# A change to a kernel

A Trainium2 kernel in raw Bass. Each change is traced through the code before it is run; then its result is given, and at the end why.

## The inputs

The reference program's inputs, by name, type and shape:

~~~text
L0_attn_x: float32 [4, 1024, 128]
L0_attn_Wq: float32 [128, 128]
L0_attn_bq: float32 [128]
L0_attn_Wk: float32 [128, 128]
L0_attn_bk: float32 [128]
L0_attn_Wv: float32 [128, 128]
L0_attn_bv: float32 [128]
L0_attn_Wo: float32 [128, 128]
L0_attn_bo: float32 [128]
L0_attn_rel_key: float32 [256, 8]
L0_ffn_w1_w: float32 [512, 128]
L0_ffn_w1_s: float32 [512]
L0_ffn_w2_w: float32 [512, 128]
L0_ffn_w2_s: float32 [512]
L0_ffn_h1_w: float32 [512, 512]
L0_ffn_h1_s: float32 [512]
L0_ffn_h2_w: float32 [512, 512]
L0_ffn_h2_s: float32 [512]
L0_ffn_w3_w: float32 [128, 512]
L0_ffn_w3_s: float32 [128]
~~~

## The kernel

This version passes the check below. Parts that the changes do not touch are left out, as marked.

~~~python
import concourse.bass as bass
from concourse import mybir
from contextlib import ExitStack
F32 = mybir.dt.float32
F32R = mybir.dt.float32r
BF16 = mybir.dt.bfloat16
ALU = mybir.AluOpType
ACT = mybir.ActivationFunctionType
AX = mybir.AxisListType
B, S, E = 4, 1024, 128
HD, H = 8, 16
P = 256
HID = 512
TOK = B * S
BLK = 128
NB = S // BLK
HG = 4
UNITS = B * H // HG
PARTS = 3
ROWS = PARTS * PARTS * HD
KROWS = 96
EPS = 1e-5
SCALE = float(HD) ** -0.5
# ... lines 24 to 28 left out
SLOTS = 4
PBUFS = 3
NG = len(GROUPS)
STEPS = NG * HG
RCH = 16
CHUNKS = 2 * BLK // RCH
HALF = CHUNKS // 2
QB = HG * NB
BG = H // HG
DROW = B * H * S
DVROW = B * H * 32
KINDS = 3
BIASCOLS = QB * KINDS * BLK
FC = 512
NC = S // FC
NT = FC // 128
NZ = 4
HC = HID // 128
def is_first(u):
    return isinstance(u, int) and u == 0
def ap(handle, offset, dims):
    return bass.AP(handle, offset, dims)
# ... lines 51 to 57 left out
def attention_ffn(nc, x, Wq, bq, Wk, bk, Wv, bv, Wo, bo, rel, w1, s1, w2, s2, h1, sh1, h2, sh2, w3, s3, out):
    with ExitStack() as ctx:
        ctx.enter_context(nc.allow_non_contiguous_dma(reason="small parameters"))
        build(nc, ctx, x, Wq, bq, Wk, bk, Wv, bv, Wo, bo, rel, w1, s1, w2, s2, h1, sh1, h2, sh2, w3, s3, out)
def build(nc, ctx, x, Wq, bq, Wk, bk, Wv, bv, Wo, bo, rel, w1, s1, w2, s2, h1, sh1, h2, sh2, w3, s3, out):
    def sb(name, shape, dt=F32, where=ctx):
        return where.enter_context(nc.sbuf_tensor(name, shape, dt))
    def ps(name, shape, where=ctx):
        return where.enter_context(nc.psum_tensor(name, shape, F32))
    def sem(name):
        return ctx.enter_context(nc.semaphore(name))
    q_dram = nc.dram_tensor("q_dram", [PARTS, HD, B * H, S], BF16, kind="Internal")
    k_dram = nc.dram_tensor("k_dram", [HD, PARTS, B * H, S], BF16, kind="Internal")
    m_dram = nc.dram_tensor("m_dram", [PARTS, B * H, S], BF16, kind="Internal")
    v_dram = nc.dram_tensor("v_dram", [128, NB, B * H, 32], F32, kind="Internal")
    g_dram = nc.dram_tensor("g_dram", [HD, PARTS, P], BF16, kind="Internal")
    gx_dram = nc.dram_tensor("gx_dram", [HD, 2], F32, kind="Internal")
# ... lines 75 to 83 stand in the diff
    bv_b = sb("bv_b", [128, NB, 128], F32, one)
    rel_t = sb("rel_t", [HD, P], F32, one)
    rel_s = sb("rel_s", [HD, P], F32, one)
    rel_r = sb("rel_r", [HD, P], F32, one)
    rel_p = sb("rel_p", [HD, PARTS, P], BF16, one)
    gx = sb("gx", [HD, 2], F32, one)
    g_ext = sb("g_ext", [128, 2], F32, one)
    hmask = sb("hmask", [128, H], F32, one)
    x_all = sb("x_all", [128, TOK], F32, one)
    xh = sb("xh", [128, NB, 128], F32, one)
    stats = sb("stats", [128, NB, 6], F32, one)
    mv = sb("mv", [128, NB, 2], F32, one)
    var_e, std, rstd, nmr = (sb(n, [128, NB], F32, one) for n in ("var_e", "std", "rstd", "nmr"))
    xT = sb("xT", [128, S], F32, one)
    qf, kf, q_rest, k_rest = (sb(n, [128, S], F32, one) for n in ("qf", "kf", "q_rest", "k_rest"))
    q_parts, k_parts = (sb(n, [128, PARTS, S], BF16, one) for n in ("q_parts", "k_parts"))
    q_pos = sb("q_pos", [128, S], F32, one)
    k_ext = sb("k_ext", [128, 2], F32, one)
    k_sel = sb("k_sel", [128, 2, H], F32, one)
    m_neg, m_rest = (sb(n, [H, S], F32, one) for n in ("m_neg", "m_rest"))
    m_parts = sb("m_parts", [H, PARTS, S], BF16, one)
    v_st = sb("v_st", [128, NB, H, 32], F32, one)
    pone = ExitStack()
    p_tr, p_q, p_k, p_v = (ps(n, [128, S], pone) for n in ("p_tr", "p_q", "p_k", "p_v"))
    s_alone = sem("s_alone")
    s_par = sem("s_par")
    s_gs = sem("s_gs")
    s_gst = sem("s_gst")
    s_gld = sem("s_gld")
    s_rw = sem("s_rw")
    s_pool = sem("s_pool")
# ... lines 115 to 122 left out
    s_kx = sem("s_kx")
    s_sel = sem("s_sel")
    s_hi = sem("s_hi")
    s_rest = sem("s_rest")
    s_mid = sem("s_mid")
    s_low = sem("s_low")
    s_pos = sem("s_pos")
    s_u = sem("s_u")
    s_mneg = sem("s_mneg")
    s_mhi = sem("s_mhi")
# ... lines 133 to 138 stand in the diff
        body(0, True, False)
# ... lines 140 to 145 stand in the diff
            def tokens(b):
                sp.dma_start(x_all[:, b * S:(b + 1) * S].rearrange("p (t e) -> p t e", e=E),
                             ap(x.tensor, b * (S * E), [[E, 128], [128 * E, NB], [1, E]])).then_inc(s_xin, 16)
            tokens(0)
            for dst, src in ((wq_sb[:, :], Wq), (wk_sb[:, :], Wk), (wv_sb[:, :], Wv),
                             (bq_c[:, :], bq.rearrange("(p a) -> p a", a=1)),
                             (bk_c[:, :], bk.rearrange("(p a) -> p a", a=1)),
                             (r0_c[:, :], ap(rel.tensor, 0, [[0, H], [1, HD], [1, 1]])),
                             (bv_b[:, :, :], ap(bv.tensor, 0, [[0, 128], [0, NB], [1, 128]])),
                             (rel_t[:, :], ap(rel.tensor, 0, [[1, HD], [HD, P]]))):
                sp.dma_start(dst, src).then_inc(s_par, 16)
            sp.wait_ge(s_gs, 8)
            sp.dma_start(g_dram.ap(), rel_p[:, :, :]).then_inc(s_gst, 16)
# ... lines 159 to 165 stand in the diff
            for b in range(1, B):
                sp.wait_ge(s_xin, b * 16)
                tokens(b)
            sp.wait_ge(s_rw, 32)
            def shift(b):
                sp.wait_ge(s_mr, b * 2 + 2)
                sp.dma_start(ap(m_dram, b * (H * S), [[S, H], [DROW, PARTS], [1, S]]), m_parts[:, :, :]).then_inc(s_mst, 16)
            def batch(b, first, last):
                if not first:
                    shift(b - 1)
                for part, made in enumerate((s_hi, s_mid, s_low)):
                    sp.wait_ge(made, b * 2 + 2)
                    sp.dma_start(ap(q_dram, part * (HD * DROW) + b * (H * S), [[S, H], [DROW, HD], [1, S]]),
                                 q_parts[:, part, :]).then_inc(s_qst, 16)
                    sp.dma_start(ap(k_dram, part * DROW + b * (H * S), [[S, H], [PARTS * DROW, HD], [1, S]]),
                                 k_parts[:, part, :]).then_inc(s_kst, 16)
                    if part == 1:
                        sp.wait_ge(s_vst, b + 1)
# ... lines 184 to 230 stand in the diff
                dve.wait_ge(s_xin, b * 16 + 16)
                for t in range(NB):
                    last = nc.vector.bn_stats(stats[:, t, :], tile(t))
                last.then_inc(s_ln, 1)
                wait_alone(dve, s_ln, b * LNS + 1, s_alone)
                for t in range(NB):
                    last = nc.vector.bn_aggr(mv[:, t, :], stats[:, t, :])
                last.then_inc(s_ln, 1)
                dve.wait_ge(s_ln, b * LNS + 2)
                nc.vector.tensor_scalar(var_e[:, :], mv[:, :, 1], EPS, None, ALU.add).then_inc(s_ln, 1)
# ... lines 241 to 248 left out
                for t in range(NB):
                    last = nc.vector.tensor_scalar(xh[:, t, :], tile(t), rstd[:, t:t + 1], nmr[:, t:t + 1],
                                                   ALU.mult, ALU.add)
                last.then_inc(s_xh, 1)
            def shift_rest(b):
                dve.wait_ge(s_mhi, b * 2 + 1)
                nc.vector.tensor_tensor(m_rest[:, :], m_neg[:, :], m_parts[:, 0, :], ALU.subtract).then_inc(s_mr, 1)
            def shift_low(b):
                dve.wait_ge(s_mhi, b * 2 + 2)
                nc.vector.tensor_tensor(m_parts[:, 2, :], m_rest[:, :], m_parts[:, 1, :], ALU.subtract).then_inc(s_mr, 1)
            def batch(b, first, last_batch):
                if not last_batch:
# ... lines 261 to 264 left out
                nc.vector.tensor_reduce(out=k_ext[:, 0:1], in_=kf[:, :], op=ALU.max, axis=AX.X).then_inc(s_kx, 1)
                nc.vector.tensor_reduce(out=k_ext[:, 1:2], in_=kf[:, :], op=ALU.min, axis=AX.X).then_inc(s_kx, 1)
                dve.wait_ge(s_kx, b * KX + 2)
                nc.vector.tensor_tensor(k_ext[:, :], k_ext[:, :], g_ext[:, :], ALU.add).then_inc(s_kx, 1)
                dve.wait_ge(s_kx, b * KX + 3)
                nc.vector.tensor_tensor(k_ext[:, 0:1], k_ext[:, 0:1], k_ext[:, 1:2], ALU.subtract).then_inc(s_kx, 1)
# ... lines 271 to 273 left out
                for e in range(2):
                    last = nc.vector.tensor_scalar(k_sel[:, e, :], hmask[:, :], k_ext[:, e:e + 1], None, ALU.mult)
                last.then_inc(s_sel, 1)
                dve.wait_ge(s_hi, b * 2 + 1)
                nc.vector.tensor_tensor(q_rest[:, :], qf[:, :], q_parts[:, 0, :], ALU.subtract).then_inc(s_rest, 1)
                dve.wait_ge(s_hi, b * 2 + 2)
                nc.vector.tensor_tensor(k_rest[:, :], kf[:, :], k_parts[:, 0, :], ALU.subtract).then_inc(s_rest, 1)
                dve.wait_ge(s_v, b + 1)
                if not first:
                    dve.wait_ge(s_vout, b * 16)
                nc.vector.tensor_tensor(v_st[:, :, :, 0:HD], p_v[:, :].rearrange("p (n h d) -> p n h d", n=NB, h=H),
                                        bv_b[:, :, :].rearrange("p n (h d) -> p n h d", h=H), ALU.add).then_inc(s_vst, 1)
                if not first:
                    shift_low(b - 1)
                dve.wait_ge(s_mid, b * 2 + 1)
                nc.vector.tensor_tensor(q_parts[:, 2, :], q_rest[:, :], q_parts[:, 1, :], ALU.subtract).then_inc(s_low, 1)
# ... lines 290 to 302 stand in the diff
            def transposed(b, first):
                if not first:
                    act.wait_ge(s_v, b)
                for j in range(2):
                    act.wait_ge(s_tr, b * 2 + j + 1)
                    nc.scalar.activation(xT[:, j * 512:(j + 1) * 512], p_tr[:, j * 512:(j + 1) * 512],
                                         ACT.Identity).then_inc(s_xT, 1)
            def shift_mid(b):
# ... lines 311 to 316 stand in the diff
                    act.wait_ge(s_u, b * 2)
# ... lines 318 to 325 stand in the diff
                act.wait_ge(s_qf, b + 1)
                nc.scalar.activation(q_parts[:, 0, :], qf[:, :], ACT.Identity).then_inc(s_hi, 1)
                act.wait_ge(s_kf, b + 1)
                nc.scalar.activation(k_parts[:, 0, :], kf[:, :], ACT.Identity).then_inc(s_hi, 1)
                nc.scalar.activation(q_pos[:, :], qf[:, :], ACT.Relu).then_inc(s_pos, 1)
                if not first:
                    shift_mid(b - 1)
                if not last_batch:
                    transposed(b + 1, False)
                act.wait_ge(s_rest, b * 2 + 1)
                nc.scalar.activation(q_parts[:, 1, :], q_rest[:, :], ACT.Identity).then_inc(s_mid, 1)
                act.wait_ge(s_rest, b * 2 + 2)
                nc.scalar.activation(k_parts[:, 1, :], k_rest[:, :], ACT.Identity).then_inc(s_mid, 1)
                for j in range(2):
                    act.wait_ge(s_u, b * 2 + j + 1)
                    nc.scalar.activation(m_neg[:, j * 512:(j + 1) * 512], p_tr[0:H, j * 512:(j + 1) * 512],
                                         ACT.Identity, scale=-1.0).then_inc(s_mneg, 1)
                act.wait_ge(s_mneg, b * 2 + 2)
                if not first:
                    act.wait_ge(s_mst, b * 16)
# ... lines 346 to 357 stand in the diff
                    pe.wait_ge(s_xT, 2)
                elif not first:
                    pe.wait_ge(s_mneg, b * 2 - 2)
                for t in range(NB):
                    last = nc.tensor.transpose(p_tr[:, t * 128:(t + 1) * 128], xh[:, t, :], ident[:, :])
                    if t % 4 == 3:
                        last.then_inc(s_tr, 1)
            def project_qk(b, first):
                pe.wait_ge(s_xT, b * 2 + 2)
# ... lines 367 to 373 left out
            def project_v(b, first):
                if not first:
                    pe.wait_ge(s_vst, b)
                for t in range(NB):
# ... lines 378 to 380 left out
            def bound(b):
                pe.wait_ge(s_sel, b + 1)
                pe.wait_ge(s_pos, b + 1)
                for j in range(2):
                    c = slice(j * 512, (j + 1) * 512)
                    nc.tensor.matmul(p_tr[0:H, c], k_sel[:, 0, :], q_pos[:, c], start=True, stop=False)
                    nc.tensor.matmul(p_tr[0:H, c], k_sel[:, 1, :], qf[:, c], start=False, stop=True).then_inc(s_u, 1)
            def batch(b, first, last_batch):
                if not last_batch:
                    transposes(b + 1, False)
                    project_qk(b + 1, False)
                bound(b)
# ... lines 393 to 405 stand in the diff
    o_rcp = sb("o_rcp", [128, QB], F32, two)
    ptwo = ExitStack()
    p_s = [ps(f"p_s{p}", [128, TCOLS], ptwo) for p in range(SLOTS)]
# ... lines 409 to 417 stand in the diff
    t_pv = sem("t_pv")
    t_bmm = sem("t_bmm")
    t_bev = sem("t_bev")
    t_beva = sem("t_beva")
    t_far = sem("t_far")
    t_near = sem("t_near")
    t_oraw = sem("t_oraw")
    t_otr = sem("t_otr")
    t_rcp = sem("t_rcp")
# ... lines 427 to 430 left out
    ADDS = sum(HG for g in range(NG) if any(i - j < KINDS for j, i, _ in GROUPS[g]))
    CH_STEP = [4,5,8,9,12,13,16,17,20,21,24,25,28,29,32,33]
    NDVE = CHUNKS - len(ACT_CH)
    def dve_count(c):
        return sum(1 for k in range(c + 1) if k not in ACT_CH)
    def act_count(c):
        return sum(1 for k in range(c + 1) if k in ACT_CH)
# ... lines 438 to 441 left out
        for j, i, n in GROUPS[g]:
            got.append((j, i, n, col))
            col += n * BLK
        return got
    def term_pieces(g):
        return [(j, i - j, min(KINDS - (i - j), n), col) for j, i, n, col in pieces(g) if i - j < KINDS]
    def bias_q(buf, kind, c):
        r = (c % HALF) * RCH
        return bias[buf][:, 0:BIASCOLS].rearrange("p (q k r) -> p k q r", k=KINDS, r=BLK)[:, kind, :, r:r + RCH]
# ... lines 451 to 470 stand in the diff
                    load_qk(i * 2 + p + 2, p)
                    sp.wait_ge(t_pv, i * (2 * NG) + (p + 1) * NG)
                    load_v(i * 2 + p + 2, p)
        @block.gpsimd
        def _(pool):
            def masks(n, buf, c):
                r = c * RCH
                wait_alone(pool, t_bev, n[0], t_alone)
                nc.gpsimd.affine_select(out=bias_q(buf, 2, c), in_=bias_q(buf, 0, c), compare_op=ALU.is_ge, fill=0.0,
                                        base=-1 - r, pattern=[[0, QB], [-1, RCH]], channel_multiplier=1).then_inc(t_far, 1)
                wait_alone(pool, t_far, n[1], t_alone)
                nc.gpsimd.affine_select(out=bias_q(buf, 0, c), in_=bias_q(buf, 0, c), compare_op=ALU.is_ge, fill=MASKED,
                                        base=r, pattern=[[0, QB], [1, RCH]], channel_multiplier=-1).then_inc(t_near, 1)
# ... lines 484 to 493 left out
        def _(pe):
            def scores(T, p, s, first=False):
                g, h = divmod(s, HG)
                if not first:
                    pe.wait_ge(t_exp, T - SLOTS + 1)
                for j, i, n, c in pieces(g):
                    last = nc.tensor.matmul(p_s[s % SLOTS][:, c:c + n * BLK],
                                            k_sb[p][:, h * S + j * BLK:h * S + (j + 1) * BLK],
                                            q_sb[p][:, h * S + i * BLK:h * S + (i + n) * BLK], start=True, stop=True)
                last.then_inc(t_s, 1)
            def relative(before, p, c, first=False):
# ... lines 505 to 507 left out
                q = q_sb[p][:, :].rearrange("k (q r) -> k r q", r=BLK)
                bank = p_b[c % 2]
                for k in range(RCH):
                    r = (c % HALF) * RCH + k
                    w0 = P - 1 - r if c < HALF else BLK - 1 - r
                    last = nc.tensor.matmul(bank[:, k * QB:(k + 1) * QB], rel_w[:, w0:w0 + BLK], q[:, r, :],
# ... lines 514 to 520 left out
            def values(need_exp, p, g, piece):
# ... lines 522 to 527 left out
                for h in range(HG):
                    last = nc.tensor.matmul(p_o[32 * h:32 * h + 32, i * BLK:(i + n) * BLK],
                                            v_sb[p][:, j, h * 32:(h + 1) * 32],
# ... lines 531 to 534 left out
            def outputs(done):
                pe.wait_ge(t_oraw, done)
                for n in range(NB):
                    last = nc.tensor.transpose(p_o[:, n * BLK:(n + 1) * BLK], o_raw[:, n * BLK:(n + 1) * BLK], ident[:, :])
                last.then_inc(t_otr, 1)
            def unit(u, p, last_unit):
                T0 = u * STEPS
                for s in range(HG, STEPS):
                    g, h = divmod(s, HG)
                    scores(T0 + s, p, s)
                    if s == HG + OUT_AT and not is_first(u):
                        outputs(u)
                    if g == 1 and h == 2:
                        pe.wait_ge(t_v[p], loads(u, p))
                        if not is_first(u):
                            pe.wait_ge(t_o, u)
                    if h >= 2:
                        values(T0 + g * HG, p, g - 1, h - 2)
                    c = chunk_at(s)
                    if not last_unit and c is not None:
                        if c == 0:
                            pe.wait_ge(t_q[1 - p], 2 * loads_next(u, p))
# ... lines 557 to 559 left out
                else:
                    pe.wait_ge(t_k[1 - p], loads_next(u, p))
                    for s in range(HG):
# ... lines 563 to 570 left out
            pe.wait_ge(t_q[0], 32)
            for c in range(CHUNKS):
                relative(copies(0, 0, c) if c >= 2 else None, 0, c, first=c < 2)
            pe.wait_ge(t_k[0], 16)
            for s in range(HG):
# ... lines 576 to 588 left out
        def _(dve):
            def add(T, p, s):
                g, h = divmod(s, HG)
# ... lines 592 to 596 left out
                start = h * (NB * KINDS * BLK) + j * (KINDS * BLK) + k * TCOLS
                if len(terms) == 2 and terms[1][2] == n:
                    term = bias[p][:, start:start + 4 * KINDS * BLK * 2].rearrange(
                        "p (t k x) -> p t k x", t=2, x=TCOLS)[:, :, 0:n, 0:BLK]
                    cols = p_s[s % SLOTS][:, :].rearrange("p (t k x) -> p t k x", t=2, x=BLK)
                    last = nc.vector.tensor_tensor(cols, cols, term, ALU.add)
                else:
                    for j, k, n, col in terms:
                        start = h * (NB * KINDS * BLK) + j * (KINDS * BLK) + k * TCOLS
                        term = bias[p][:, start:start + n * TCOLS].rearrange("p (k x) -> p k x", x=TCOLS)[:, :, 0:BLK]
                        cols = p_s[s % SLOTS][:, col:col + n * BLK].rearrange("p (k x) -> p k x", x=BLK)
                        last = nc.vector.tensor_tensor(cols, cols, term, ALU.add)
# ... lines 609 to 617 left out
            def outputs(done):
                dve.wait_ge(t_otr, done)
                o_t = p_o[:, :].rearrange("p (q d) -> p q d", d=32)
                nc.vector.reciprocal(o_rcp[:, :], o_t[:, :, HD]).then_inc(t_rcp, 1)
                dve.wait_ge(t_rcp, done)
                dst = o_all[:, bass.ds((done - 1) * (QB * HD), QB * HD)]
                nc.vector.tensor_tensor(dst.rearrange("p (q d) -> p q d", d=HD), o_t[:, :, 0:HD],
                                        o_rcp[:, :].unsqueeze(2).broadcast_to([128, QB, HD]), ALU.mult).then_inc(t_o, 1)
            def unit(u, p, last_unit):
                for s in range(HG, STEPS):
                    add(u * STEPS + s, p, s)
                    if s == HG + OUT_AT and not is_first(u):
# ... lines 630 to 633 left out
                if not last_unit:
                    ready(u + 1)
                    for s in range(HG):
                        add((u + 1) * STEPS + s, 1 - p, s)
# ... lines 638 to 641 left out
            for s in range(HG):
                add(s, 0, s)
# ... lines 644 to 652 left out
        def _(act):
            def exps(u, p, s):
                g, h = divmod(s, HG)
                if term_pieces(g):
                    act.wait_ge(t_add, u * ADDS + sum(1 for k in range(s + 1) if term_pieces(k // HG)))
# ... lines 658 to 664 left out
            def unit(u, p, last_unit):
                for s in range(HG, STEPS):
                    g, h = divmod(s, HG)
# ... lines 668 to 681 left out
                if not last_unit:
                    for s in range(EXP_FIRST, HG):
                        exps(u + 1, 1 - p, s)
            for c in sorted(ACT_CH):
                copy_bank(c + 1, 0, c)
            for s in range(HG):
                exps(0, 0, s)
            unit(0, 0, False)
            unit(1, 1, False)
            with act.Fori(1, UNITS // 2 - 1) as i:
                for p in range(2):
                    unit(i * 2 + p, p, False)
            unit(UNITS - 2, 0, False)
# ... lines 695 to 701 stand in the diff
    bo_b = sb("bo_b", [128, NC * NT, 128])
    s1_c, s2_c, sh1_c, sh2_c = (sb(n, [128, HC]) for n in ("s1_c", "s2_c", "sh1_c", "sh2_c"))
    s3_c = sb("s3_c", [128, 1])
    WEIGHTS = [("w1", w1, HC, E), ("w2", w2, HC, E), ("h1", h1, HC, HID), ("h2", h2, HC, HID), ("w3", w3, 1, HID)]
    whi = [sb(f"{n}_hi", [128, cols // 128, rows * 128], F32R) for n, _, rows, cols in WEIGHTS]
    wlo = [sb(f"{n}_lo", [128, cols // 128, rows * 128], F32R) for n, _, rows, cols in WEIGHTS]
    x1_all = sb("x1_all", [128, TOK])
    x1T_hi = sb("x1T_hi", [128, S], F32R)
    x1T_lo = sb("x1T_lo", [128, S], F32R)
    act_f = [sb(f"act_f{k}", [128, HC, FC]) for k in range(NC)]
    xres = sb("xres", [128, NB, 128])
    o_cur = sb("o_cur", [128, NB, 128])
    oT = sb("oT", [128, S])
    y = sb("y", [128, NB, 128])
    zT = sb("zT", [128, S])
# ... lines 717 to 723 stand in the diff
    nat = ExitStack()
    wnat = [sb(f"{n}_nat", [128, rows, cols], F32, nat) for n, _, rows, cols in WEIGHTS]
    nat.close()
    hid_hi = [[sb(f"hid{k}_{l}_hi", [128, HC, FC], F32R) for l in range(2)] for k in range(NC)]
    hid_lo = [[sb(f"hid{k}_{l}_lo", [128, HC, FC], F32R) for l in range(2)] for k in range(NC)]
    p_z = [ps(f"p_z{k}", [128, FC]) for k in range(NZ)]
    p_pre = [ps(f"p_pre{k}", [128, FC]) for k in range(NC)]
    p_post = [ps(f"p_post{k}", [128, FC]) for k in range(NC)]
    a_alone = sem("a_alone")
    a_small = sem("a_small")
    a_wl = [sem(f"a_wl{n}") for n in range(len(WEIGHTS))]
    a_w = sem("a_w")
    a_whi, a_wlo = sem("a_whi"), sem("a_wlo")
    a_low = sem("a_low")
    a_sum = sem("a_sum")
# ... lines 739 to 770 left out
    wbanks = [(w, k, rows) for w, (_, _, rows, cols) in enumerate(WEIGHTS) for k in range(cols // 128)]
    with nc.Block() as block:
        @block.sync
        def _(sp):
            def weight(n):
                sp.dma_start(wnat[n][:, :, :], WEIGHTS[n][1].rearrange("(r p) c -> p r c", p=128)).then_inc(a_wl[n], 16)
            weight(0)
            weight(1)
            for dst, src in [(wo_sb[:, :], Wo), (bo_b[:, :, :], ap(bo.tensor, 0, [[0, 128], [0, NB], [1, 128]])),
# ... lines 780 to 783 left out
            def tokens(n):
                sp.dma_start(xres[:, :, :], ap(x.tensor, n * (S * E), [[E, 128], [128 * E, NB], [1, E]])).then_inc(r_x, 16)
            def store(n):
                sp.wait_ge(w_dv, n * POST + POST)
                sp.dma_start(ap(out.tensor, n * (S * E), [[E, 128], [128 * E, NB], [1, E]]),
                             res[:, :, :]).then_inc(w_out, 16)
            tokens(0)
            for n in range(2, len(WEIGHTS)):
# ... lines 792 to 798 left out
            with sp.Fori(1, B - 1) as n:
                turn(n)
            store(B - 2)
            store(B - 1)
            sp.wait_ge(w_out, 16 * B)
        @block.gpsimd
        def _(pool):
            def gather(n, first):
                if not first:
                    pool.wait_ge(r_otr, n * NC)
                src = o_all[:, bass.ds(n * (NB * 128), NB * 128)].rearrange("p (g n d) -> p n g d", g=BG, n=NB)
                nc.gpsimd.tensor_copy(o_cur[:, :, :].rearrange("p n (g d) -> p n g d", g=BG), src).then_inc(r_oc, 1)
            turns(pool, B, gather)
        @block.tensor
        def _(pe):
            def weight_bank(i):
                w, k, rows = wbanks[i]
                if k == 0:
                    pe.wait_ge(a_wl[w], 16)
                if i >= NZ:
                    pe.wait_ge(a_whi, i - NZ + 1)
                    pe.wait_ge(a_wlo, i - NZ + 1)
                for r in range(rows):
                    last = nc.tensor.transpose(p_z[i % NZ][:, r * 128:(r + 1) * 128],
                                               wnat[w][:, r, k * 128:(k + 1) * 128], ident[:, :])
                last.then_inc(a_w, 1)
            def transposes(dst, src, t0):
                for t in range(NT):
                    last = nc.tensor.transpose(dst[:, t * 128:(t + 1) * 128], src(t0 + t), ident[:, :])
# ... lines 828 to 846 left out
            def post_transpose(n, first):
                for k in range(NC):
# ... lines 849 to 851 left out
                    transposes(p_post[k], lambda t: zT[:, t * 128:(t + 1) * 128], k * NT).then_inc(w_tr, 1)
            def layer(n, l, k, first, low_parts):
# ... lines 854 to 860 left out
                for idx, (tl, tk, w, o) in enumerate(TILES):
                    if (tl, tk) != (l, k):
                        continue
                    if idx >= NZ:
                        s, per, place = reader(idx - NZ)
                        pe.wait_ge(s, n * per + place + 1)
                    elif not first:
                        s, per, place = reader(max(i for i in range(ZT) if i % NZ == idx))
                        pe.wait_ge(s, n * per + place + 1 - per)
                    bank = p_z[idx % NZ]
                    cols = slice(o * 128, (o + 1) * 128)
                    for j in range(len(hi)):
                        nc.tensor.matmul(bank[:, :], whi[w][:, j, cols], hi[j], start=(j == 0), stop=False)
                        if low_parts:
                            nc.tensor.matmul(bank[:, :], wlo[w][:, j, cols], hi[j], start=False, stop=False)
                        last = nc.tensor.matmul(bank[:, :], whi[w][:, j, cols], lo[j], start=False,
# ... lines 877 to 885 left out
            pe.wait_ge(a_wlo, len(wbanks))
# ... lines 887 to 899 left out
                    for k in range(NC):
                        layer_of(l, k)
                if not last:
                    pre_hidden(n + 1)
                for k in range(NC):
                    layer_of(3, k)
            def batches(low_parts):
                turn(0, True, False, low_parts)
                turn(1, False, False, low_parts)
# ... lines 909 to 917 stand in the diff
            with pe.If(low < 1):
                batches(False)
            post_transpose(B - 1, False)
        @block.scalar
        def _(act):
            def weight_bank(i):
                w, k, rows = wbanks[i]
                act.wait_ge(a_w, i + 1)
                nc.scalar.activation(whi[w][:, k, :], p_z[i % NZ][:, 0:rows * 128], ACT.Copy).then_inc(a_whi, 1)
            def pre_oT(n, first):
# ... lines 928 to 941 left out
            def activations(n, l, k, first):
# ... lines 943 to 945 left out
                for idx, (tl, tk, w, o) in enumerate(TILES):
                    if (tl, tk) == (l, k) and not (l == 0 and w == 1):
                        act.wait_ge(f_z, n * ZT + idx + 1)
                        nc.scalar.activation(act_f[k][:, o, :], p_z[idx % NZ][:, :], fn,
                                             scale=sc[:, o:o + 1]).then_inc(f_act, 1)
                        if l > 0:
                            nc.scalar.activation(hid_hi[k][l % 2][:, o, :], p_z[idx % NZ][:, :], fn,
                                                 scale=sc[:, o:o + 1]).then_inc(f_ghi, 1)
            def outputs(n, first):
                if not first:
                    act.wait_ge(w_tr, n * NC)
                for k in range(NC):
                    idx = ZT - NC + k
                    act.wait_ge(f_z, n * ZT + idx + 1)
                    nc.scalar.activation(zT[:, k * FC:(k + 1) * FC], p_z[idx % NZ][:, :], ACT.Copy,
# ... lines 961 to 991 left out
                    pre_hi(n + 1, False)
                outputs(n, first)
            turn(0, True, False)
            with act.Fori(1, B - 1) as n:
                turn(n, False, False)
            turn(B - 1, False, True)
            post_root(B - 1)
        @block.vector
        def _(dve):
# ... lines 1001 to 1008 stand in the diff
                last.then_inc(chain, 1)
                wait_alone(dve, chain, base + k, a_alone)
                for t in range(NB):
                    last = nc.vector.bn_aggr(mv[:, t, :], st[:, t, :])
                last.then_inc(chain, 1)
                dve.wait_ge(chain, base + k + 1)
                nc.vector.tensor_scalar(ve[:, :], mv[:, :, 1], EPS, None, ALU.add).then_inc(chain, 1)
            def pre_step(ins, n, k):
                ins.then_inc(r_dv, 1)
# ... lines 1018 to 1024 left out
            def pre_y(n, first):
                if not first:
                    dve.wait_ge(r_xtr, n * NC)
                for k in range(NC):
                    dve.wait_ge(r_y, n * NC + k + 1)
                    nc.vector.tensor_tensor(y[:, k * NT:(k + 1) * NT, :], p_pre[k][:, :].rearrange("p (t e) -> p t e", e=E),
                                            bo_b[:, k * NT:(k + 1) * NT, :], ALU.add).then_inc(r_dv, 1)
                dve.wait_ge(r_dv, n * PRE + 2)
                statistics(st3, mv3, ve3, lambda t: y[:, t, :], r_dv, n * PRE, 3)
            def pre_x1(n):
                dve.wait_ge(r_sd, n * 2 + 1)
                scale_shift(n, 6)
                for t in range(NB):
                    last = nc.vector.tensor_scalar(y[:, t, :], y[:, t, :], rs3[:, t:t + 1], nm3[:, t:t + 1],
                                                   ALU.mult, ALU.add)
                pre_step(last, n, 8)
                dve.wait_ge(r_x, n * 16 + 16)
                pre_step(nc.vector.tensor_tensor(x1_rows(n), y[:, :, :], xres[:, :, :], ALU.add), n, 9)
                statistics(st3, mv3, ve3, lambda t: x1_all[:, bass.ds(n * S + t * E, E)], r_dv, n * PRE, 10)
            def pre_xh(n):
                dve.wait_ge(r_sd, n * 2 + 2)
                scale_shift(n, 13)
                for t in range(NB):
                    last = nc.vector.tensor_scalar(y[:, t, :], x1_all[:, bass.ds(n * S + t * E, E)], rs3[:, t:t + 1],
                                                   nm3[:, t:t + 1], ALU.mult, ALU.add)
                last.then_inc(r_dv, 1)
            def pre_lo(n):
                for k in range(NC):
                    c = slice(k * FC, (k + 1) * FC)
                    dve.wait_ge(r_hi, n * NC + k + 1)
                    nc.vector.tensor_tensor(x1T_lo[:, c], p_pre[k][:, :], x1T_hi[:, c].bitcast(F32),
                                            ALU.subtract).then_inc(r_lo, 1)
            def post_statistics(n):
                for k in range(NC):
                    dve.wait_ge(w_tr, n * NC + k + 1)
                statistics(st4, mv4, ve4, lambda t: p_post[t // NT][:, (t % NT) * 128:(t % NT + 1) * 128],
                           w_dv, n * POST, 1)
            def post_out(n, first):
# ... lines 1063 to 1067 left out
                for t in range(NB):
                    last = nc.vector.tensor_scalar(res[:, t, :], p_post[t // NT][:, (t % NT) * 128:(t % NT + 1) * 128],
                                                   mv4[:, t, 0:1], rs4[:, t:t + 1], ALU.subtract, ALU.mult)
                last.then_inc(w_dv, 1)
                dve.wait_ge(w_dv, n * POST + 5)
                nc.vector.tensor_tensor(res[:, :, :], res[:, :, :], x1_rows(n), ALU.add).then_inc(w_dv, 1)
            def split(n, l, k, o):
# ... lines 1075 to 1080 left out
                nc.vector.tensor_tensor(hid_lo[k][l % 2][:, o, :], src, hid_hi[k][l % 2][:, o, :].bitcast(F32),
                                        ALU.subtract).then_inc(f_lo, 1)
            def gated(n, k):
                for o in range(HC):
# ... lines 1085 to 1087 left out
                    nc.vector.scalar_tensor_tensor(out=act_f[k][:, o, :], in0=p_z[idx % NZ][:, :],
# ... lines 1089 to 1095 left out
                    split(n, l, k, o)
            dve.wait_ge(a_small, 7 * 16)
            weight_bank(0)
            weight_bank(1)
            pre_y(0, True)
            pre_x1(0)
            for i in range(2, 6):
                weight_bank(i)
            pre_xh(0)
            for i in range(6, len(wbanks)):
# ... lines 1106 to 1118 stand in the diff
            def turn(n, first, last):
                gated(n, 0)
                if not last:
                    pre_y(n + 1, False)
                gated(n, 1)
                if not first:
                    post_statistics(n - 1)
                splits(n, 1, 0)
                if not last:
                    pre_x1(n + 1)
# ... lines 1129 to 1139 left out
            with dve.Fori(2, B - 1) as n:
                turn(n, False, False)
            turn(B - 1, False, True)
            post_statistics(B - 1)
            post_out(B - 1, False)
# ... lines 1145 to 1147 left out
def kernel(**inputs):
# ... lines 1149 to 1158 left out
    args.append(nc.dram_tensor("out_dram", (B, S, E), _mybir.dt.float32, kind="ExternalOutput").ap())
# ... lines 1160 to 1162 left out
~~~

## The check

Each version is built for the chip and then run in the instruction-level simulator with its race detector on. The run must end, and the outputs must be finite and agree with the reference within bounds. A version can fail by a data race, a semaphore race, a deadlock, NaN or inf, wrong values, a read of memory that it has not written, or a refusal by the build. The simulator fills memory that was never written with NaN and refuses most reads of bytes that still belong to an earlier tile. The race detector takes semaphore waits and drains, with what follows from them, as order. Queue order serves between TensorE's matmuls and transposes, except in the row-tile case below; on another engine it does not order a compute instruction's write after an earlier compute instruction's read, whatever the distance. It also counts as data races, when nothing orders them, two engines on one PSUM bank and 32-partition quadrant, reads included; two matmuls from different row tiles of one tiling mode into one bank and quadrant; and two Pool instructions in which different Q7 cores both read or both write the same 16 partitions, the cores being counted from each operand's start partition. A wait on an engine's compute instruction covers its earlier compute instructions. Most reads of SBUF or PSUM bytes last written under another tensor's name are refused, padding included.

## Change 1, to the kernel above

~~~diff
--- before.py
+++ after.py
@@ -75,9 +75,10 @@
     ident = sb("ident", [128, 128])
     rel_w = sb("rel_w", [KROWS, P + BLK], BF16)
     o_all = sb("o_all", [128, UNITS * NB * 32])
-    qk_stack = ExitStack()
-    q_sb = [sb(f"q_sb{p}", [KROWS, HG * S], BF16, qk_stack) for p in range(2)]
-    k_sb = [sb(f"k_sb{p}", [KROWS, HG * S], BF16, qk_stack) for p in range(2)]
+    operands = ExitStack()
+    q_sb = [sb(f"q_sb{p}", [KROWS, HG * S], BF16, operands) for p in range(2)]
+    k_sb = [sb(f"k_sb{p}", [KROWS, HG * S], BF16, operands) for p in range(2)]
+    v_sb = [sb(f"v_sb{p}", [128, NB, HG * 32], F32, operands) for p in range(2)]
     one = ExitStack()
     wq_sb, wk_sb, wv_sb = (sb(n, [128, 128], F32, one) for n in ("wq_sb", "wk_sb", "wv_sb"))
     bq_c, bk_c, r0_c, kb_c = (sb(n, [128, 1], F32, one) for n in ("bq_c", "bk_c", "r0_c", "kb_c"))
@@ -133,6 +134,9 @@
     s_mr = sem("s_mr")
     s_vst = sem("s_vst")
     s_qst, s_kst, s_mst, s_vout = sem("s_qst"), sem("s_kst"), sem("s_mst"), sem("s_vout")
+    t_q = [sem(f"t_q{p}") for p in range(2)]
+    t_k = [sem(f"t_k{p}") for p in range(2)]
+    t_v = [sem(f"t_v{p}") for p in range(2)]
     LNS = 5
     KX = 4
     def batches(eng, body):
@@ -140,6 +144,18 @@
         with eng.Fori(1, B - 1) as b:
             body(b, False, False)
         body(B - 1, False, True)
+    sp = nc.sync
+    def load_qk(u, p):
+        at = u * (HG * S)
+        sp.dma_start(q_sb[p][0:ROWS, :], ap(q_dram, at,
+                     [[DROW, PARTS * HD], [0, PARTS], [1, HG * S]])).then_inc(t_q[p], 16)
+        sp.dma_start(q_sb[p][ROWS:ROWS + PARTS, :], ap(m_dram, at,
+                     [[DROW, PARTS], [1, HG * S]])).then_inc(t_q[p], 16)
+        sp.dma_start(k_sb[p][0:ROWS, :], ap(k_dram, at,
+                     [[0, PARTS], [DROW, PARTS * HD], [1, HG * S]])).then_inc(t_k[p], 16)
+    def load_v(u, p):
+        sp.dma_start(v_sb[p][:, :, :], ap(v_dram, u * (HG * 32),
+                     [[NB * DVROW, 128], [DVROW, NB], [1, HG * 32]])).then_inc(t_v[p], 16)
     with nc.Block() as block:
         @block.sync
         def _(sp):
@@ -159,7 +175,7 @@
             sp.dma_start(gx_dram.ap(), gx[:, :]).then_inc(s_gst, 16)
             sp.wait_ge(s_gst, 32)
             sp.dma_start(g_ext[:, :], ap(gx_dram, 0, [[0, H], [2, HD], [1, 2]])).then_inc(s_gld, 16)
-            sp.wait_ge(s_pool, 1)
+            sp.wait_ge(s_pool, 3)
             sp.dma_start(rel_w[0:ROWS, 0:P], ap(g_dram, 0, [[0, PARTS], [P, HD * PARTS], [1, P]])).then_inc(s_rw, 16)
             sp.dma_start(rel_w[0:ROWS, P:P + BLK],
                          ap(g_dram, 0, [[0, PARTS], [P, HD * PARTS], [1, BLK]])).then_inc(s_rw, 16)
@@ -184,47 +200,37 @@
                         sp.dma_start(ap(v_dram, b * (H * 32), [[NB * DVROW, 128], [DVROW, NB], [1, H * 32]]),
                                      v_st[:, :, :, :].rearrange("p n h d -> p n (h d)")).then_inc(s_vout, 16)
             batches(sp, batch)
-            shift(B - 1)
+            sp.wait_ge(s_pool, 12)
             sp.wait_ge(s_vout, 16 * B)
             sp.wait_ge(s_qst, 16 * PARTS * B)
             sp.wait_ge(s_kst, 16 * PARTS * B)
+            sp.wait_ge(s_mst, 16 * (B - 1))
+            for p in range(2):
+                load_qk(p, p)
+                load_v(p, p)
+            shift(B - 1)
             sp.wait_ge(s_mst, 16 * B)
         @block.gpsimd
         def _(pool):
             def step(ins, n):
                 ins.then_inc(s_pool, 1)
                 pool.wait_ge(s_pool, n)
-            step(nc.gpsimd.memset(rel_w[64:KROWS, :], 0.0), 1)
-            step(nc.gpsimd.memset(ident[:, :], 0.0), 2)
-            step(nc.gpsimd.memset(hmask[:, :], 1.0), 3)
-            step(nc.gpsimd.memset(v_st[:, :, :, HD:32], 0.0), 4)
+            step(nc.gpsimd.memset(ident[:, :], 0.0), 1)
             step(nc.gpsimd.affine_select(out=ident[:, :], in_=ident[:, :], compare_op=ALU.not_equal, fill=1.0,
-                                         base=0, pattern=[[-1, 128]], channel_multiplier=1), 5)
+                                         base=0, pattern=[[-1, 128]], channel_multiplier=1), 2)
+            step(nc.gpsimd.memset(rel_w[64:KROWS, :], 0.0), 3)
+            step(nc.gpsimd.memset(hmask[:, :], 1.0), 4)
             step(nc.gpsimd.affine_select(out=hmask[:, :], in_=hmask[:, :], compare_op=ALU.is_ge, fill=0.0,
-                                         base=0, pattern=[[-HD, H]], channel_multiplier=1), 6)
+                                         base=0, pattern=[[-HD, H]], channel_multiplier=1), 5)
             step(nc.gpsimd.affine_select(out=hmask[:, :], in_=hmask[:, :], compare_op=ALU.is_ge, fill=0.0,
-                                         base=HD - 1, pattern=[[HD, H]], channel_multiplier=-1), 7)
+                                         base=HD - 1, pattern=[[HD, H]], channel_multiplier=-1), 6)
+            step(nc.gpsimd.memset(v_st[:, :, :, HD:32], 0.0), 7)
             step(nc.gpsimd.memset(v_st[:, :, :, HD:HD + 1], 1.0), 8)
             for p in range(2):
                 step(nc.gpsimd.memset(q_sb[p][64:KROWS, :], 0.0), 9 + 2 * p)
                 step(nc.gpsimd.memset(k_sb[p][64:KROWS, :], 1.0), 10 + 2 * p)
         @block.vector
         def _(dve):
-            dve.wait_ge(s_par, 8 * 16)
-            nc.vector.tensor_tensor(kb_c[:, :], bk_c[:, :], r0_c[:, :], ALU.add).then_inc(s_gs, 1)
-            nc.vector.tensor_scalar(rel_s[:, :], rel_t[:, :], rel_t[:, 0:1], None, ALU.subtract).then_inc(s_gs, 1)
-            dve.wait_ge(s_gs, 2)
-            nc.vector.tensor_reduce(out=gx[:, 0:1], in_=rel_s[:, :], op=ALU.max, axis=AX.X).then_inc(s_gs, 1)
-            nc.vector.tensor_reduce(out=gx[:, 1:2], in_=rel_s[:, :], op=ALU.min, axis=AX.X).then_inc(s_gs, 1)
-            nc.vector.tensor_copy(rel_p[:, 0, :], rel_s[:, :]).then_inc(s_gs, 1)
-            dve.wait_ge(s_gs, 5)
-            nc.vector.tensor_tensor(rel_r[:, :], rel_s[:, :], rel_p[:, 0, :], ALU.subtract).then_inc(s_gs, 1)
-            dve.wait_ge(s_gs, 6)
-            nc.vector.tensor_copy(rel_p[:, 1, :], rel_r[:, :]).then_inc(s_gs, 1)
-            dve.wait_ge(s_gs, 7)
-            nc.vector.tensor_tensor(rel_p[:, 2, :], rel_r[:, :], rel_p[:, 1, :], ALU.subtract).then_inc(s_gs, 1)
-            dve.wait_ge(s_gld, 16)
-            dve.wait_ge(s_pool, 8)
             def layernorm(b, first):
                 tile = lambda t: x_all[:, b * S + t * E:b * S + (t + 1) * E] if isinstance(b, int) \
                     else x_all[:, bass.ds(b * S + t * E, E)]
@@ -290,13 +296,26 @@
                 dve.wait_ge(s_mid, b * 2 + 2)
                 nc.vector.tensor_tensor(k_parts[:, 2, :], k_rest[:, :], k_parts[:, 1, :], ALU.subtract).then_inc(s_low, 1)
             layernorm(0, True)
+            dve.wait_ge(s_par, 8 * 16)
+            nc.vector.tensor_tensor(kb_c[:, :], bk_c[:, :], r0_c[:, :], ALU.add).then_inc(s_gs, 1)
+            nc.vector.tensor_scalar(rel_s[:, :], rel_t[:, :], rel_t[:, 0:1], None, ALU.subtract).then_inc(s_gs, 1)
+            dve.wait_ge(s_gs, 2)
+            nc.vector.tensor_reduce(out=gx[:, 0:1], in_=rel_s[:, :], op=ALU.max, axis=AX.X).then_inc(s_gs, 1)
+            nc.vector.tensor_reduce(out=gx[:, 1:2], in_=rel_s[:, :], op=ALU.min, axis=AX.X).then_inc(s_gs, 1)
+            nc.vector.tensor_copy(rel_p[:, 0, :], rel_s[:, :]).then_inc(s_gs, 1)
+            dve.wait_ge(s_gs, 5)
+            nc.vector.tensor_tensor(rel_r[:, :], rel_s[:, :], rel_p[:, 0, :], ALU.subtract).then_inc(s_gs, 1)
+            dve.wait_ge(s_gs, 6)
+            nc.vector.tensor_copy(rel_p[:, 1, :], rel_r[:, :]).then_inc(s_gs, 1)
+            dve.wait_ge(s_gs, 7)
+            nc.vector.tensor_tensor(rel_p[:, 2, :], rel_r[:, :], rel_p[:, 1, :], ALU.subtract).then_inc(s_gs, 1)
+            dve.wait_ge(s_gld, 16)
+            dve.wait_ge(s_pool, 8)
             batches(dve, batch)
             shift_rest(B - 1)
             shift_low(B - 1)
         @block.scalar
         def _(act):
-            act.wait_ge(s_gs, 1)
-            act.wait_ge(s_par, 8 * 16)
             def root(b):
                 act.wait_ge(s_ln, b * LNS + 3)
                 nc.scalar.activation(std[:, :], var_e[:, :], ACT.Sqrt).then_inc(s_std, 1)
@@ -311,6 +330,8 @@
                 act.wait_ge(s_mr, b * 2 + 1)
                 nc.scalar.activation(m_parts[:, 1, :], m_rest[:, :], ACT.Identity).then_inc(s_mhi, 1)
             def batch(b, first, last_batch):
+                if not last_batch:
+                    root(b + 1)
                 act.wait_ge(s_q, b + 1)
                 if not first:
                     act.wait_ge(s_rest, b * 2)
@@ -318,8 +339,6 @@
                 nc.scalar.activation(qf[:, :], p_q[:, :], ACT.Identity, bias=bq_c[:, 0:1]).then_inc(s_qf, 1)
                 act.wait_ge(s_k, b + 1)
                 nc.scalar.activation(kf[:, :], p_k[:, :], ACT.Identity, bias=kb_c[:, 0:1]).then_inc(s_kf, 1)
-                if not last_batch:
-                    root(b + 1)
                 if not first:
                     act.wait_ge(s_qst, b * (16 * PARTS))
                     act.wait_ge(s_kst, b * (16 * PARTS))
@@ -346,12 +365,13 @@
                 nc.scalar.activation(m_parts[:, 0, :], m_neg[:, :], ACT.Identity).then_inc(s_mhi, 1)
             root(0)
             transposed(0, True)
+            act.wait_ge(s_par, 8 * 16)
+            act.wait_ge(s_gs, 1)
             batches(act, batch)
             shift_mid(B - 1)
         @block.tensor
         def _(pe):
-            pe.wait_ge(s_par, 8 * 16)
-            pe.wait_ge(s_pool, 8)
+            pe.wait_ge(s_pool, 2)
             def transposes(b, first):
                 pe.wait_ge(s_xh, b + 1)
                 if isinstance(b, int) and b == 1:
@@ -393,13 +413,13 @@
                 if not last_batch:
                     project_v(b + 1, False)
             transposes(0, True)
+            pe.wait_ge(s_par, 8 * 16)
             project_qk(0, True)
             project_v(0, True)
             batches(pe, batch)
     pone.close()
     one.close()
     two = ExitStack()
-    v_sb = [sb(f"v_sb{p}", [128, NB, HG * 32], F32, two) for p in range(2)]
     bias = [sb(f"bias{p}", [128, BIASCOLS + 1024], F32, two) for p in range(2)]
     probs = [sb(f"probs{p}", [128, HG, TCOLS], F32, two) for p in range(PBUFS)]
     o_raw = sb("o_raw", [128, S], F32, two)
@@ -409,9 +429,6 @@
     p_o = ps("p_o", [128, S], ptwo)
     p_b = [ps(f"p_b{p}", [128, 512], ptwo) for p in range(2)]
     t_alone = sem("t_alone")
-    t_q = [sem(f"t_q{p}") for p in range(2)]
-    t_k = [sem(f"t_k{p}") for p in range(2)]
-    t_v = [sem(f"t_v{p}") for p in range(2)]
     t_s = sem("t_s")
     t_add = sem("t_add")
     t_exp = sem("t_exp")
@@ -451,20 +468,6 @@
     with nc.Block() as block:
         @block.sync
         def _(sp):
-            def load_qk(u, p):
-                at = u * (HG * S)
-                sp.dma_start(q_sb[p][0:ROWS, :], ap(q_dram, at,
-                             [[DROW, PARTS * HD], [0, PARTS], [1, HG * S]])).then_inc(t_q[p], 16)
-                sp.dma_start(q_sb[p][ROWS:ROWS + PARTS, :], ap(m_dram, at,
-                             [[DROW, PARTS], [1, HG * S]])).then_inc(t_q[p], 16)
-                sp.dma_start(k_sb[p][0:ROWS, :], ap(k_dram, at,
-                             [[0, PARTS], [DROW, PARTS * HD], [1, HG * S]])).then_inc(t_k[p], 16)
-            def load_v(u, p):
-                sp.dma_start(v_sb[p][:, :, :], ap(v_dram, u * (HG * 32),
-                             [[NB * DVROW, 128], [DVROW, NB], [1, HG * 32]])).then_inc(t_v[p], 16)
-            for p in range(2):
-                load_qk(p, p)
-                load_v(p, p)
             with sp.Fori(0, UNITS // 2 - 1) as i:
                 for p in range(2):
                     sp.wait_ge(t_s, i * (2 * STEPS) + (p + 1) * STEPS)
@@ -695,7 +698,7 @@
             unit(UNITS - 1, 1, True)
     ptwo.close()
     two.close()
-    qk_stack.close()
+    operands.close()
     stage3(nc, ctx, sb, ps, sem, ident, o_all, x, Wo, bo, w1, s1, w2, s2, h1, sh1, h2, sh2, w3, s3, out)
 def stage3(nc, ctx, sb, ps, sem, ident, o_all, x, Wo, bo, w1, s1, w2, s2, h1, sh1, h2, sh2, w3, s3, out):
     wo_sb = sb("wo_sb", [128, 128])
@@ -717,7 +720,7 @@
     res = sb("res", [128, NB, 128])
     st3, st4 = (sb(n, [128, NB, 6]) for n in ("st3", "st4"))
     mv3, mv4 = (sb(n, [128, NB, 2]) for n in ("mv3", "mv4"))
-    low_max = sb("low_max", [128, len(WEIGHTS)])
+    low_max = sb("low_max", [128, sum(cols // 128 for _, _, _, cols in WEIGHTS)])
     low_any = sb("low_any", [128, 1])
     low_flag = sb("low_flag", [1, 1], mybir.dt.int32)
     ve3, sd3, rs3, nm3, ve4, sd4, rs4 = (sb(n, [128, NB]) for n in ("ve3", "sd3", "rs3", "nm3", "ve4", "sd4", "rs4"))
@@ -909,9 +912,9 @@
                 with pe.Fori(2, B - 1) as n:
                     turn(n, False, False, low_parts)
                 turn(B - 1, False, True, low_parts)
+            pe.wait_ge(a_low, 2)
+            nc.tensor.matmul(p_post[0][0:1, 0:128], low_any[:, :], ident[:, :], start=True, stop=True).then_inc(a_sum, 1)
             pe.wait_ge(a_low, 3)
-            nc.tensor.matmul(p_post[0][0:1, 0:128], low_any[:, :], ident[:, :], start=True, stop=True).then_inc(a_sum, 1)
-            pe.wait_ge(a_low, 4)
             low = pe.value_load(low_flag[0:1, 0:1], min_val=0, max_val=1)
             with pe.If(low > 0):
                 batches(True)
@@ -1001,8 +1004,9 @@
             def weight_bank(i):
                 w, k, rows = wbanks[i]
                 dve.wait_ge(a_whi, i + 1)
-                nc.vector.tensor_tensor(wlo[w][:, k, :], p_z[i % NZ][:, 0:rows * 128],
-                                        whi[w][:, k, :].bitcast(F32), ALU.subtract).then_inc(a_wlo, 1)
+                nc.vector.tensor_tensor_reduce(wlo[w][:, k, :], p_z[i % NZ][:, 0:rows * 128],
+                                               whi[w][:, k, :].bitcast(F32), 1.0, 0.0, ALU.subtract, ALU.abs_max,
+                                               low_max[:, i:i + 1]).then_inc(a_wlo, 1)
             def statistics(st, mv, ve, src, chain, base, k):
                 for t in range(NB):
                     last = nc.vector.bn_stats(st[:, t, :], src(t))
@@ -1106,13 +1110,8 @@
                 weight_bank(i)
             pre_lo(0)
             dve.wait_ge(a_wlo, len(wbanks))
-            for w in range(len(WEIGHTS)):
-                last = nc.vector.tensor_reduce(out=low_max[:, w:w + 1], in_=wlo[w][:, :, :].bitcast(F32), op=ALU.max,
-                                               axis=AX.XY, apply_absolute_value=True)
-            last.then_inc(a_low, 1)
+            nc.vector.tensor_scalar(low_max[:, :], low_max[:, :], 0.0, None, ALU.is_gt).then_inc(a_low, 1)
             dve.wait_ge(a_low, 1)
-            nc.vector.tensor_scalar(low_max[:, :], low_max[:, :], 0.0, None, ALU.is_gt).then_inc(a_low, 1)
-            dve.wait_ge(a_low, 2)
             nc.vector.tensor_reduce(out=low_any[:, :], in_=low_max[:, :], op=ALU.max, axis=AX.X).then_inc(a_low, 1)
             dve.wait_ge(a_sum, 1)
             nc.vector.tensor_reduce(out=low_flag[:, :], in_=p_post[0][0:1, 0:128], op=ALU.max, axis=AX.X).then_inc(a_low, 1)
~~~

### Trace

1. Hunks in the diff's order.
- `v_sb` moves from `two` into `operands` (old `qk_stack`), so it exists from phase one on.
- `t_q`, `t_k`, `t_v` are created earlier; `load_qk` and `load_v` move to `build` with `sp = nc.sync`.
- The `rel_w` DMA waits `s_pool` 3 instead of 1.
- SP tail: waits `s_pool` 12 and `s_mst` 48, loads units 0 and 1, then `shift(B - 1)`.
- Pool setup steps are renumbered; `ident` comes first.
- The DVE relative-table block moves behind `layernorm(0, True)`.
- ACT: `s_gs`/`s_par` waits move behind `transposed(0, True)`; `root(b + 1)` moves to the head of `batch`.
- PE: waits `s_pool` 2 first, `s_par` after `transposes(0, True)`.
- Phase two loses its initial loads.
- Stage three: `low_max` widens, `tensor_tensor_reduce` replaces subtract plus five reductions, and `a_low` counts drop by one.

2. Space. `v_sb` is 8*128*4 = 4096 bytes each, so 8192 more in phase one. Persistent tensors: 512 + 768 + 16384 + 32768 + 8192 = 58624. The `one` group sums to about 98920 (x_all and v_st are 16384 each, the four float q/k tiles 16384 together). About 157.5 KB stands against about 208 KiB usable. Phase two holds the same tensors as before. `low_max` grows from 20 to 56 bytes, with stage three near 199 KB. Stack order also holds: `two.close()` precedes `operands.close()`. Space closes.

3. Pool order. Step 1 memsets `ident`, 2 selects its diagonal, 3 zeroes `rel_w[64:96]`, 4 to 6 make `hmask`, 7 and 8 fill `v_st`, 9 to 12 fill `q_sb`/`k_sb` rows 64 to 95. Each step waits its own count, which answers the Trainium skill's GPSIMD warning that consecutive Pool instructions are no barrier between cores. Is every reader behind the right number? `pe.wait_ge(s_pool, 2)` covers `ident`. `sp.wait_ge(s_pool, 3)` covers the rows the `rel_w` DMA overwrites (64 to 71). `dve.wait_ge(s_pool, 8)` still precedes `batches`, covering `hmask`. The `v_st` store waits `s_vst`, which DVE raises only after that wait. PE's `bound` reads `k_sel` through `s_sel`, also behind DVE's wait. All closed.

4. DVE start. `layernorm(0, True)` needs `s_xin` 16 (SP's first DMA) and the root from ACT. ACT begins with `root(0)`, waiting `s_ln` 3, with nothing ahead of it. `xh` goes out, PE transposes after `s_xh` 1 and `s_pool` 2, ACT copies `xT` after `s_tr`. None of these reads a parameter. DVE then waits `s_par` 128 and raises `s_gs` to 8; SP waits 8, stores, loads `g_ext`, raises `s_gld`. SP waits for nothing from PE or ACT before that point, so no cycle forms. `kb_c` is made by the first `s_gs` increment, and `act.wait_ge(s_gs, 1)` still precedes `batches`; `bq_c` follows `s_par`. PE's weights are read in `project_qk`, behind its own `s_par` wait.

5. `root(b + 1)` at the head of ACT's batch. Could it wait on something that needs `s_qf` or `s_kf` of the same batch? Batch 0: it waits `s_ln` 5 + 3 = 8. That count comes from DVE's `layernorm(1)`. DVE's batch opens with `if not last_batch:`, whose body and the next lines are left out. The printed waits of `layernorm` are `s_xin` 32 and its own `s_ln`; SP issues every token load before its batches. Middle trip b = 1: DVE must first finish batch 0, needing `s_mid` 2, `s_hi` 2 and `s_v` 1, all from ACT batch 0 or PE `project_v(0)`. The end of ACT's batch 0 needs `s_u` 2, from PE `bound(0)`, needing `s_sel` and `s_pos` of batch 0. PE reaches it after `transposes(1)` and `project_qk(1)`, which need `s_xh` 2 and `s_xT` 4; both come from work DVE and ACT do earlier in batch 0. Last trip has no root. No cycle appears in the printed lines.

6. `std` is a single buffer. Can `root(b + 1)` overwrite it while DVE still uses it for batch b? Its wait is on the third increment of the next `layernorm`, which DVE raises after the earlier reads; a wait on an engine's compute instruction covers its earlier compute instructions. `var_e` is ordered the same way by `s_std`. Per-semaphore increment sequences on ACT keep their order, so counts are unaffected.

7. The early loads. After `batches`, `shift(0)`, `shift(1)` and `shift(2)` have been issued, so `s_mst` can reach exactly 48, and 48 means all three landed. Units 0 and 1 are heads 0 to 7, all of batch 0. `m_dram` offsets read are 0 to 8191 in each part; `shift(3)` writes from 3*16384 = 49152 up to 65535 of each part, with DROW = 65536. These are disjoint. `q_dram` and `k_dram` are complete at 192 each, `v_dram` at 64. Destination rows 64 to 95 were memset before `s_pool` 12. No phase-one instruction reads `q_sb`, `k_sb` or `v_sb`.

8. Do the loads survive the block boundary? They may still be in flight, but their destinations stay allocated under the same names until `operands.close()`. PE's printed waits `t_q[0]` 32, `t_k[0]` 16 and `t_v[p]` remain, and each buffer receives the same increments as before: 32, 16, 16. The Trainium skill's DMA page says only the full count means landed, and these are full counts. `shift(B - 1)` is still waited with `s_mst` 64, so `m_parts` is free before phase two reuses its bytes, and later units read complete `m_dram`.

9. `sp = nc.sync` inside `build`: the block functions shadow it with their parameter, while the helpers use the engine object. Other engines already mix `nc.vector` with `dve` inside loops, so the loop expression `i * 2 + p + 2` is issued on the same engine. Closed.

10. `tensor_tensor_reduce`. Inputs are `p_z` in PSUM and `whi` in SBUF: one PSUM tensor, legal for VectorE. Main output is `wlo`, the same type the old subtract wrote; the accumulator column is fp32 `[128, 1]`. Bank count is 1 + 1 + 4 + 4 + 4 = 14, and `low_max` has 14 columns, so i = 0 to 13 each own one. Arguments read as scale 1.0, start 0.0, subtract, then absolute maximum: |hi/lo remainder| from zero. Whether the builder takes that positional form is not shown; the names and values fit it coherently. The result is taken before rounding to `wlo`, so it can only mark more weights as nonzero, and that selects the fuller branch.

11. Is the accumulator read late? The Trainium skill's VectorE page counts it as a second instruction. DVE waits `a_wlo` 14 before the in-place `is_gt`, so the completion of the last operation, and the earlier ones with it, is ordered. All 14 columns are written first.

12. `a_low`: `is_gt` gives 1, `low_any` waits 1 and gives 2, PE waits 2 for the matmul, DVE waits `a_sum` and gives 3, PE waits 3 before `value_load`. This is consistent, with no printed user of 4 left.

13. Weighing. No race, cycle or missing write follows from the printed lines. The riskiest new access is the load of `m_dram` ahead of the last shift, closed by `sp.wait_ge(s_mst, 16 * (B - 1))` and the disjoint offsets. The residue is builder acceptance of the fused reduction and the left-out head of DVE's batch. The forecast is a pass.

Verdict before the run: it passes the check (chance of passing: 79 in 100).

### Result

The version was refused by the build.

~~~text
AssertionError: tensor_tensor_reduce: (op0=subtract, op1=abs_max) has no custom-DVE op; supported combos are [('add', 'add'), ('add', 'max'), ('add', 'min'), ('mult', 'add'), ('mult', 'max'), ('subtract', 'max')]
  line 702, in build: stage3(nc, ctx, sb, ps, sem, ident, o_all, x, Wo, bo, w1, s1, w2, s2, h1, sh1, h2, sh2, w3, s3, out)
  line 1002, in stage3: @block.vector
  line 1102, in _: weight_bank(0)
  line 1007, in weight_bank: nc.vector.tensor_tensor_reduce(wlo[w][:, k, :], p_z[i % NZ][:, 0:rows * 128],
~~~

## Trying a fix

The build refuses `tensor_tensor_reduce` because `op0=subtract, op1=abs_max` has no custom operation. The stack places it at line 1007, reached from the first call, `weight_bank(0)`, at line 1102. Change 1 set this off when it fused the remainder with its absolute maximum; step 13 left builder acceptance as residue. The listed pair `('subtract', 'max')` is no cure: starting from 0.0 it misses a column whose nonzero remainders are all negative, and then `low_flag` could choose the shorter branch. A repair that keeps the 14 columns of `low_max` can use a legal subtraction, an absolute maximum into each of them, and an order between the two. In `weight_bank` a plain `tensor_reduce` can follow each subtraction behind `a_wlo`. Its own semaphore leaves the bank counts and the shortened `a_low` chain untouched. No other printed line uses the refused pair.

~~~diff
--- before.py
+++ after.py
@@ -739,4 +739,5 @@
     a_whi, a_wlo = sem("a_whi"), sem("a_wlo")
     a_low = sem("a_low")
+    a_red = sem("a_red")
     a_sum = sem("a_sum")
     r_x = sem("r_x")
@@ -1005,7 +1006,9 @@
                 w, k, rows = wbanks[i]
                 dve.wait_ge(a_whi, i + 1)
-                nc.vector.tensor_tensor_reduce(wlo[w][:, k, :], p_z[i % NZ][:, 0:rows * 128],
-                                               whi[w][:, k, :].bitcast(F32), 1.0, 0.0, ALU.subtract, ALU.abs_max,
-                                               low_max[:, i:i + 1]).then_inc(a_wlo, 1)
+                nc.vector.tensor_tensor(wlo[w][:, k, :], p_z[i % NZ][:, 0:rows * 128],
+                                        whi[w][:, k, :].bitcast(F32), ALU.subtract).then_inc(a_wlo, 1)
+                dve.wait_ge(a_wlo, i + 1)
+                nc.vector.tensor_reduce(out=low_max[:, i:i + 1], in_=wlo[w][:, k, :].bitcast(F32), op=ALU.max,
+                                        axis=AX.X, apply_absolute_value=True).then_inc(a_red, 1)
             def statistics(st, mv, ve, src, chain, base, k):
                 for t in range(NB):
@@ -1110,5 +1113,5 @@
                 weight_bank(i)
             pre_lo(0)
-            dve.wait_ge(a_wlo, len(wbanks))
+            dve.wait_ge(a_red, len(wbanks))
             nc.vector.tensor_scalar(low_max[:, :], low_max[:, :], 0.0, None, ALU.is_gt).then_inc(a_low, 1)
             dve.wait_ge(a_low, 1)
~~~

Both operations and the absolute-value argument were used by the passing kernel. Each reduction waits for its subtraction, and `a_red` 14 orders all columns before `is_gt`; `a_wlo` still ends at 14 and `a_low` at 3. One more semaphore is taken, and no SBUF bytes are added. The larger risk is that the early loads, the moved waits and the reordered root have only been built; their printed waits look closed. Chance of passing: 85 in 100.

The patched version passed the check.

The run confirms that the refused call was the fault and that the whole kernel, with the early loads and moved waits, passes in the simulator; the patched version was not run on a chip. The patch cures the fault. It gives up the fusion: `weight_bank` now makes 14 reductions, each behind its subtraction, with `a_red` added. They could also stand after the old `a_wlo` wait, with `is_gt` still waiting for them. No hunk was tested alone. The try's words that the other changes "have only been built" say too much: the build of change 1 stopped in `weight_bank(0)`, when the builder had taken the calls of the first two phases.

## Why change 1 failed

The builder takes a fused `tensor_tensor_reduce` only for a pair of operations that has its own op; that both operations exist is not enough. The rule comes from the assertion, and no wait or semaphore count plays a part in it. Before the change the question did not arise: the subtraction and the absolute maximum were separate instructions, each in a form that builds.

On a chip. The build refuses this version, so no program exists and nothing reaches a chip.

The trace in hindsight. Step 10 went wrong. It admitted "Whether the builder takes that positional form is not shown; the names and values fit it coherently" and went on to the meaning of the result. It checked PSUM use, output type and column count, but assumed that these two ALU operations can be paired in one fused instruction. The printed code gave a warning: absolute maximum had been obtained through `apply_absolute_value=True` on `tensor_reduce` with `ALU.max`, and `ALU.abs_max` with this builder call appears nowhere in the printed passing lines. The Trainium skill's VectorE page says that an instruction selects a micro-op program and that throughput modes exist only where one was written, a hint that a fused form has to be provided for; the exact table was first shown by the message.

Step 11 rests on the same assumption: its wait on `a_wlo` would order the earlier banks, but it orders the result of a call that the builder refuses. The forecast of step 13 fell with step 10, although step 13 named builder acceptance as a residue. Steps 2 to 9 and 12 concern changes that the patched version keeps, the 14 columns of `low_max` and the shorter `a_low` chain among them, and it passed with them.

To carry over. When a change fuses an elementwise operation and a reduction into a builder call that the printed kernel does not already use with that pair, treat the pair of operations as a legality question of its own. Checking operand memories, dtypes and semaphore counts does not answer it.
